# A change to a kernel

A Trainium2 kernel in raw Bass. Each change is traced through the code before it is run; then its result is given, and at the end why.

## The inputs

From the reference program:

~~~python
kernel_name = 'mk_seq_preln_d1_jaxref_r8_9dc5e4'
~~~

The reference program's inputs, by name, type and shape:

~~~text
L0_attn_x: float32 [4, 1024, 128]
L0_attn_Wq: float32 [1024, 128]
L0_attn_Wk: float32 [1024, 128]
L0_attn_Wv: float32 [1024, 128]
L0_attn_Wo: float32 [128, 1024]
L0_attn_bo: float32 [128]
L0_ffn_w_gate: float32 [352, 128]
L0_ffn_w_up: float32 [352, 128]
L0_ffn_w_down: float32 [128, 352]
~~~

## The kernel

This version passes the check below. Parts that the changes do not touch are left out, as marked.

~~~python
import math
from contextlib import ExitStack
import concourse.bass as bass
from concourse import mybir
F32 = mybir.dt.float32
F32R = mybir.dt.float32r
BF16 = mybir.dt.bfloat16
F16 = mybir.dt.float16
U32 = mybir.dt.uint32
ALU = mybir.AluOpType
ACT = mybir.ActivationFunctionType
AX = mybir.AxisListType
P = 128
B, N, DIM = 4, 1024, 128
HEADS, DH = 16, 64
FF = 352
PAIRS = HEADS // 2
NPAIR = B * PAIRS
TILES = B * N // P
TB = N // P
HALF = N // 2
JT = N // P
IT = HALF // P
SLOTS = JT
QB = 16
FFC = [(0, 128), (128, 128), (256, 96)]
SCALE = float(DH) ** -0.5
LN_EPS = 1e-5
SM_EPS = 1e-10
LIFT = 64.0
MAX_UNIT = 1024.0
TINY = 2.0 ** -126
EPS_LIFTED = SM_EPS * math.exp(SCALE * LIFT)
VC = 1 + DH
MAGIC_HALF = 1.5 * 2.0 ** 22
EXPONENT = 0x7F800000
MB, X0, X1 = range(3)
JOBS = [("m", X1, (0, 1), (0, 2), (0, 2)), ("k0", X0, (0, 1), (0, 2), (0, 2)), ("k1", MB, (0, 2), (0, 3), (0, 3)),
        ("q0", X0, (0, 5), (0, 6), (0, 6)), ("t0", X1, (0, 6), (0, 7), None),
        ("m", X1, (1, 1), (1, 2), (1, 2)), ("o0", X0, (1, 1), None, (1, 2)), ("q1", MB, (1, 2), (1, 3), (1, 3)),
        ("t1", X0, (1, 5), (1, 6), None), ("x", MB, (1, 5), (1, 6), None),
        ("g0", MB, (1, 7), (2, 0), (2, 2)), ("h0", MB, (1, 7), (2, 0), None), ("w2", MB, (1, 7), (2, 0), None),
        ("m", X1, (2, 1), (2, 2), (2, 2)), ("o1", X0, (2, 1), None, (2, 2)),
        ("h1", MB, (2, 3), (2, 4), None), ("w0", MB, (2, 3), (2, 4), None),
        ("u0", X1, (2, 5), None, (2, 6)), ("n0", X0, (2, 5), (2, 6), (2, 6)),
        ("g1", MB, (2, 7), (3, 0), (3, 2)), ("d", MB, (2, 6), None, (2, 7)), ("w1", MB, (2, 7), (3, 0), None),
        ("m", X1, (3, 1), (3, 2), (3, 2)), ("u1", X0, (3, 1), None, (3, 2)), ("v0", MB, (3, 3), (3, 4), (3, 4)),
        ("v1", X0, (3, 5), (3, 6), (3, 6)), ("n1", X1, (3, 5), (3, 6), (3, 6))]
ON_PE, ON_ACT, ON_DVE = 2, 3, 4
AT_ROOT, AT_STATS, AT_NORM = (2, 0), (2, 0), (2, 3)
AT_X, AT_X_END = ((2, 6), (3, 2), (3, 4), (3, 6)), ((0, 0), (1, 0))
AT_H_BEGIN, AT_H = ((3, 6),), ((0, 0), (0, 4), (1, 0), (1, 4), (1, 6))
AT_LN_STATS, AT_LN_MEAN, AT_LN = ((1, 0), (1, 4)), (1, 6), ((1, 2), (1, 4), (2, 0), (2, 2))
AT_W = ((1, 0), (1, 0), (1, 4), (1, 6), (1, 6), (1, 6))
AT_W2 = ((2, 2), (2, 2), (2, 4), (2, 6), (2, 6), (2, 6))
W_QUANT = ((5, AT_W), (7, AT_W2), (8, AT_W))
AT_W_LIFT = {AT_W: (1, 5), AT_W2: (2, 5)}
AT_X_LIFT, AT_H_LIFT = (3, 5), (0, 5)
FIRST_FFN = PAIRS + 1
EARLY = (B - 1) * TB
TWOS = EARLY // 2
VALUES = {1: ((0, 0),), 2: ((0, 1),), 3: ((0, 2),), 4: ((1, 0),), 5: ((0, 3),), 6: ((1, 1),), 7: ((1, 2), (1, 3))}
W_TURNS = ((1, 0), (0, 0), (2, 0), (2, 1), (1, 1), (0, 1))
def wait(eng, sem, n):
    if isinstance(n, int) and n <= 0:
        return
    eng.wait_ge(sem, n)
def flags(r):
    return 2 <= r <= NPAIR + 1, 1 <= r <= NPAIR, r < NPAIR
def ffn_two(r, stage):
    at = r - FIRST_FFN - stage
    return at // 2 if at >= 0 and at % 2 == 0 and at // 2 < TWOS else None
def runs(r, n):
    prev, cur, nxt = flags(r)
    name = JOBS[n][0][0]
    if name in "qkv":
        return nxt
    if name in "to":
        return prev
    if name in "xgu":
        return ffn_two(r, 1) is not None
    if name in "hd":
        return ffn_two(r, 2) is not None
    if name == "n":
        return 2 <= r <= 2 * (B - 1) and r % 2 == 0
    if name == "w":
        return r == W_QUANT[int(JOBS[n][0][1])][0]
    return cur if JOBS[n][ON_PE][0] < 3 else nxt
def job_before(r, n):
    for back in range(2):
        if r - back < 0:
            return None
        for m in reversed(range(n if back == 0 else len(JOBS))):
            if JOBS[m][1] == JOBS[n][1] and runs(r - back, m):
                return m, back
    return None
def job_ready(g, r, n):
    def of(r, last=len(JOBS)):
        return sum(1 for m in range(last) if JOBS[m][1] == JOBS[n][1] and runs(r, m))
    return sum(of(a) for a in range(r)) + of(r) * (g - r) + of(r, n + 1)
def has_max(r, k):
    prev, cur, nxt = flags(r)
    return cur if k < 2 else nxt
def job_ahead(r, k, s, bank):
    for back in range(2):
        places = [(JOBS[m][ON_PE], m) for m in range(len(JOBS)) if r >= back and JOBS[m][1] == bank and runs(r - back, m)
                  and (back or JOBS[m][ON_PE] < (k, s))]
        if places:
            place, m = max(places)
            return m, back, (r - back, *place)
    return None
def maxima_ahead(r, k, s):
    for back in range(r + 1):
        for a in reversed(range(8)):
            at = (a // 2, 4 * (a % 2))
            if (back or at <= (k, s)) and has_max(r - back, at[0]):
                return 4 * (4 * (r - back - 1) + at[0] + 2) + 2 * (a % 2), (r - back, *at)
    return None
def jobs_at(engine, r, k, s):
    return [n for n, job in enumerate(JOBS) if job[engine] == (k, s) and runs(r, n)]
def build(nc, x, wq, wk, wv, wo, bo, w_gate, w_up, w_down, out):
    with ExitStack() as ctx:
        def sb(name, shape, dt=F32):
            return ctx.enter_context(nc.sbuf_tensor(name, shape, dt))
        def psum(name, shape):
            return ctx.enter_context(nc.psum_tensor(name, shape, F32))
        def sem(name):
            return ctx.enter_context(nc.semaphore(name))
        ident = sb("ident", [P, P])
        x2 = sb("x2", [P, B, TB, DIM])
        xT = [sb(f"xT_{part}", [P, B, N], F16) for part in ("high", "low")]
        xn = sb("xn", [P, TB, DIM])
        bo_b = sb("bo_b", [P, DIM])
        eps = sb("ln_eps", [P, TB])
        half = sb("minus_half", [P, TB])
        minus = sb("minus_one", [P, TB])
        nmr = sb("minus_mean_rstd", [P, TB])
        var_eps = sb("var_eps", [P, TB])
        stats = sb("stats", [P, TB, 6])
        mv = sb("mv", [P, TB, 2])
        rstd = sb("rstd", [P, TB])
        q_hl = [sb(f"q_hl{n}", [P, N], F16) for n in range(4)]
        q_hm = [sb(f"q_hm{n}", [P, N], F16) for n in range(4)]
        k_hh = [sb(f"k_hh{n}", [P, N], F16) for n in range(4)]
        k_l1 = [sb(f"k_l1{n}", [P, N], F16) for n in range(4)]
        q_parts = [sb(f"q_{part}", [P, N], F16) for part in ("high", "low")]
        k_parts = [sb(f"k_{part}", [P, N], F16) for part in ("high", "low")]
        w_scale = sb("w_scale", [P, 3, PAIRS])
        qk_scale = sb("qk_scale", [P, PAIRS])
        head_top = sb("head_top", [PAIRS, 2])
        head_diag = sb("head_diag", [PAIRS, 2, PAIRS])
        ones_8 = sb("ones_8", [PAIRS, P])
        exp_scale = sb("exp_scale", [P, 2, PAIRS])
        k_inv = sb("k_inv", [P, PAIRS])
        k_scale = sb("k_scale", [P, PAIRS])
        lift = sb("lift", [P, 1])
        w_inv = sb("w_inv", [P, 3, PAIRS])
        wT = [sb(f"wT_{part}", [P, 3, PAIRS, P], F16) for part in ("high", "low")]
        wo_s = sb("wo_s", [P, PAIRS, DIM])
# ... lines 160 to 173 left out
        sm = psum("sm", [P, 4, 512])
# ... lines 175 to 200 left out
        s_hi = sem("hi_made")
        s_lo = sem("lo_made")
        s_dqh = [sem(f"q_high_placed{h}") for h in range(2)]
        s_dql = [sem(f"q_low_placed{h}") for h in range(2)]
# ... lines 205 to 214 left out
        s_mh = sem("max_row_high_made")
        s_mr = sem("max_row_low_made")
        s_md = [sem(f"max_rows_placed{n}") for n in range(2)]
        s_pv = sem("pv_done")
# ... lines 219 to 225 left out
        s_out = sem("out_written")
        w_banks = [st[0], st[1], st[0], st[1], ob, mb[MB]]
        ffn = Ffn(nc, sb, sem, st, sm_banks[0:2], sm_banks[2:4], [ob, mb[MB]], probs, p_low, xn,
                  (stats, mv, var_eps, rstd), (eps, half, minus))
        def output_of(g, q, k):
            pq, pk = (q, k - 2) if k >= 2 else (1 - q, k + 2)
            return 4 * (g - 1) + k - 2, pq, pk // 2, (pk % 2) * IT
        def taken(m, g):
            name, unit = JOBS[m][0], JOBS[m][ON_PE][0]
            c = int(name[1:] or 0)
            if name[0] in "qk":
                return s_lo, 4 * g + (0 if name[0] == "k" else 2) + c + 1
            if name[0] == "v":
                return s_v, 2 * g + c + 1
# ... lines 240 to 249 left out
            if name[0] in ffn.taken:
                return ffn.taken[name[0]], 2 * ffn_two(g, 2 if name[0] == "h" else 1) + c + 1
            return s_mr, 4 * (g - 1) + unit + 2
        x_t = x.rearrange("b (t p) d -> p b t d", p=P)
        out_t = out.rearrange("b (t p) d -> p (b t) d", p=P)
        block = ctx.enter_context(nc.Block())
        def rounds(eng, body):
            def alone(r):
                body(r, r, (r + 1) % 2)
            for r in range(NPAIR + 2):
                alone(r)
        @block.sync
        def _(sp):
# ... lines 263 to 270 left out
            def round_(g, r, q):
                prev, cur, nxt = flags(r)
                def place_max(k):
                    head, half = (k + 1) // 2 % 2, (k + 1) % 2
                    n, u = 2 * (q if k < 3 else 1 - q) + head, (k + 1) % 2
                    wait(sp, s_mr, 4 * (g - 1) + k + 2)
                    for part, rows in enumerate((m_high, m_low)):
                        sp.dma_start(q_hm[n][part:part + 1, half * HALF:(half + 1) * HALF]
                                     .rearrange("a (t i) -> a t i", t=IT), rows[u][:, :]).then_inc(s_md[u], 16)
# ... lines 280 to 283 left out
                if nxt:
                    n = 2 * (1 - q)
                    wait(sp, s_hi, 4 * g + 2)
                    for h in range(2):
                        high = k_parts[0][h * DH:(h + 1) * DH, :]
                        sp.dma_start(k_hh[n + h][0:DH, :], high).then_inc(s_dkh[h], 16)
                        sp.dma_start(k_hh[n + h][DH:P, :], high).then_inc(s_dkh[h], 16)
                    wait(sp, s_lo, 4 * g + 2)
                    for h in range(2):
                        sp.dma_start(k_l1[n + h][DH:P, :], k_parts[1][h * DH:(h + 1) * DH, :]).then_inc(s_dkl[h], 16)
                if cur:
                    place_max(1)
                if nxt:
                    wait(sp, s_hi, 4 * g + 4)
                    for h in range(2):
                        high = q_parts[0][h * DH:(h + 1) * DH, :]
                        sp.dma_start(q_hl[n + h][0:DH, :], high).then_inc(s_dqh[h], 16)
                        if r:
                            sp.dma_start(q_hm[n + h][DH:P, :], high).then_inc(s_dqh[h], 16)
                    wait(sp, s_lo, 4 * g + 4)
                    for h in range(2):
                        sp.dma_start(q_hl[n + h][DH:P, :], q_parts[1][h * DH:(h + 1) * DH, :]).then_inc(s_dql[h], 16)
                if cur:
                    place_max(2)
                if ffn_two(r, 2) is not None:
                    ffn.store(sp, out_t, s_out, x2, ffn_two(r, 2))
                if nxt:
                    place_max(3)
            rounds(sp, round_)
            ffn.sync(sp, out_t, s_out, x2)
        @block.gpsimd
        def _(pool):
            pool.memset(half[:, :], -0.5).then_inc(s_hf, 1)
            pool.memset(minus[:, :], -1.0).then_inc(s_hf, 1)
            pool.memset(eps[:, :], LN_EPS).then_inc(s_hf, 1)
            pool.memset(ident[:, :], 0.0).then_inc(s_id, 1)
            pool.wait_ge(s_id, 1)
            pool.affine_select(out=ident[:, :], in_=ident[:, :], compare_op=ALU.not_equal, fill=1.0,
                               base=0, pattern=[[-1, P]], channel_multiplier=1).then_inc(s_id, 1)
            for n in range(4):
                pool.memset(k_l1[n][0:DH, :].bitcast(F32), 0.0).then_inc(s_kz, 1)
            for n in range(4):
                pool.memset(q_hm[n][0:DH, :].bitcast(F32), 0.0).then_inc(s_qz, 1)
            ffn.constants(pool)
            pool.wait_ge(s_hf, 3)
            def root(b):
                pool.wait_ge(s_dl, 3 * b + 3)
                pool.tensor_tensor(var_eps[:, :], mv[:, :, 1], eps[:, :], ALU.add).then_inc(s_rs, 1)
                pool.wait_ge(s_rs, 4 * b + 1)
                pool.tensor_tensor(rstd[:, :], var_eps[:, :], half[:, :], ALU.pow).then_inc(s_rs, 1)
                pool.tensor_tensor(nmr[:, :], mv[:, :, 0], minus[:, :], ALU.mult).then_inc(s_rs, 1)
                pool.wait_ge(s_rs, 4 * b + 3)
                pool.tensor_tensor(nmr[:, :], nmr[:, :], rstd[:, :], ALU.mult).then_inc(s_rs, 1)
            def bias(b):
                pool.wait_ge(s_xn, 4 * (b + 1))
                pool.tensor_tensor(x2[:, b, :, :], x2[:, b, :, :],
                                   bo_b[:, :].unsqueeze(1).to_broadcast([P, TB, DIM]), ALU.add).then_inc(s_bo, 1)
            root(0)
            def scale_w(m, a, b):
                return pool.tensor_tensor(w_raw[:, m, a:b, :], w_raw[:, m, a:b, :],
                                          w_inv[:, m, a:b].unsqueeze(2).to_broadcast([P, b - a, DIM]), ALU.mult)
            pool.wait_ge(s_vs, 5)
            scale_w(1, 0, 4).then_inc(s_kh, 1)
            scale_w(1, 4, 8).then_inc(s_ws[1], 1)
            pool.wait_ge(s_vs, 9)
            scale_w(2, 0, 8).then_inc(s_ws[2], 1)
            pool.wait_ge(s_wl[3], 16)
            pool.tensor_tensor(wo_s[:, :, :], wo_s[:, :, :], w_scale[:, 2, :].unsqueeze(2).to_broadcast([P, PAIRS, DIM]),
                               ALU.mult).then_inc(s_ws[3], 1)
            pool.wait_ge(s_kz, 4)
            for n in range(4):
                pool.memset(k_l1[n][0:2, :], MAX_UNIT).then_inc(s_k1, 1)
            pool.wait_ge(s_c, 16)
            bias(0)
            def round_(g, r, q):
                prev, cur, nxt = flags(r)
                for k in range(4):
                    for s in range(SLOTS):
                        if cur:
                            wait(pool, s_ex, 32 * (g - 1) + 8 * k + s + 1)
                            low_part(k % 2, s).then_inc(s_lp, 1)
                        if ffn_two(r, 0) is not None and (k, s) == AT_ROOT:
                            ffn.root(pool, ffn_two(r, 0))
                        if 1 <= r < 2 * B - 1 and r % 2 and (k, s) == AT_ROOT:
                            root((r + 1) // 2)
                        if 3 <= r < 2 * B and r % 2 and (k, s) == (3, SLOTS - 1):
                            bias(r // 2)
            def low_part(b, j):
                p = probs[b][:, j, :]
                return pool.tensor_tensor(p_low[b][:, j, :], p, p.bitcast(BF16)[:, 1::2], ALU.subtract)
            rounds(pool, round_)
            ffn.gpsimd(pool)
        @block.tensor
        def _(pe):
            pe.wait_ge(s_id, 2)
            def turn_x(bank, b, c):
                pe.wait_ge(s_xn, 4 * b + 2 * c + 2)
                for t in range(4):
                    last = pe.transpose(bank[:, t * P:(t + 1) * P], xn[:, 4 * c + t, :], ident[:, :])
                return last
            def turn_w(m, h, bank):
                for a in range(4):
                    last = pe.transpose(bank[:, a * P:(a + 1) * P], w_raw[:, m, 4 * h + a, :], ident[:, :])
                last.then_inc(s_wt, 1)
            pe.wait_ge(s_ks, 1)
            pe.transpose(sm_banks[0][0:PAIRS, 0:P], qk_scale[:, :], ident[:, :]).then_inc(s_kt, 1)
            turn_x(mb[X0], 0, 0).then_inc(s_xt, 1)
            pe.wait_ge(s_kh, 1)
            turn_w(1, 0, st[0])
            turn_x(mb[MB], 0, 1).then_inc(s_xt, 1)
            pe.wait_ge(s_ks, 4)
            pe.matmul(sm_banks[0][:, P:P + 2 * PAIRS], ones_8[:, :], head_diag[:, :, :].rearrange("c h a -> c (h a)"),
                      start=True, stop=True).then_inc(s_kt, 1)
            pe.wait_ge(s_ws[0], 1)
            turn_w(0, 0, st[1])
            def turn_rest():
                pe.wait_ge(s_we, 2)
                pe.wait_ge(s_ws[2], 1)
                turn_w(2, 0, st[0])
                turn_w(2, 1, st[1])
                pe.wait_ge(s_ws[1], 1)
                turn_w(1, 1, ob)
                wait(pe, s_lo, 4)
                turn_w(0, 1, mb[MB])
            def of_pair(w, m, g):
                return w[:, m, bass.ds(g % PAIRS, 1), :].rearrange("p a n -> p (a n)")
            def of_batch(x, g, at, n):
                return x[:, bass.ds(g // PAIRS, 1), at:at + n].rearrange("p a n -> p (a n)")
            def job(name, g, r, q, n):
                bank = mb[JOBS[n][1]]
                c = int(name[1:] or 0)
                before = job_before(r, n)
                maxima = maxima_ahead(r, *JOBS[n][ON_PE]) if JOBS[n][1] != MB else None
                if maxima is not None and (before is None or maxima[1] > (r - before[1], *JOBS[before[0]][ON_PE])):
                    wait(pe, s_mx, maxima[0] + 1)
                elif before is not None:
                    wait(pe, *taken(before[0], g - before[1]))
                if r == 0 and name == "v0":
                    pe.wait_ge(s_we, 6)
                if r == 0 and name[0] in "kq":
                    pe.wait_ge(s_xe, c + 1)
                    pe.wait_ge(s_we, 1 + "kq".index(name[0]))
                if name[0] in "qk":
                    for w, a in ((0, 0), (0, 1), (1, 0)):
                        last = pe.matmul(bank[:, :], of_pair(wT[w], "qk".index(name[0]), g), of_batch(xT[a], g, c * HALF, HALF),
                                         start=(w == 0 and a == 0), stop=(w == 1))
                elif name[0] == "v":
                    for t in range(4):
                        for a, w in ((0, 0), (0, 1), (1, 0)):
                            last = pe.matmul(bank[:, t * P:(t + 1) * P], of_batch(xT[a], g, (4 * c + t) * P, P),
                                             of_pair(wT[w], 2, g), start=(w == 0 and a == 0), stop=(a == 1))
                elif name[0] == "t":
                    wait(pe, s_on, 8 * (g - 1) - 2 * (1 - c))
                    for t in range(4):
                        last = pe.transpose(bank[:, t * P:(t + 1) * P], o_n[1 - q][:, 4 * c + t, :], ident[:, :])
                elif name[0] == "o":
                    wait(pe, s_ot, 2 * (g - 2) + c + 1)
                    for t in range(4):
                        last = pe.matmul(bank[:, t * P:(t + 1) * P], oT[:, (4 * c + t) * P:(4 * c + t + 1) * P],
                                         wo_s[:, bass.ds((g - 2) % PAIRS, 1), :].rearrange("p a n -> p (a n)"),
                                         start=True, stop=True)
                elif name[0] == "n":
                    last = turn_x(bank, r // 2, c)
                elif name[0] == "w":
                    last = ffn.turn_weights(pe, bank, c, ident)
                elif name[0] in "xguhd":
                    last = ffn.job(pe, name[0], c, bank, ffn_two(r, 2 if name[0] in "hd" else 1), ident)
                else:
                    unit = JOBS[n][ON_PE][0]
                    wait(pe, s_mx, 4 * (4 * (g - 1) + unit + 2))
                    last = pe.transpose(bank[0:IT, 0:P], negm[(unit + 1) % 2][:, :], ident[:, :])
                last.then_inc(mb_ready[JOBS[n][1]], 1)
            def round_(g, r, q):
                prev, cur, nxt = flags(r)
                if r == 1:
                    pe.wait_ge(s_init, 4)
                    pe.wait_ge(s_k1, 4)
                    pe.wait_ge(s_ws[3], 1)
                for k in range(4):
                    head, half = k // 2, k % 2
                    unit = 4 * (g - 1) + k
                    def scores(d):
                        n = 2 * q + 1 if k < 2 else 2 * (1 - q)
                        h = n % 2
                        if k % 2 == 0 and d == 0:
                            wait(pe, s_dkh[h], 32 * (g + (1 if k else 0)))
                            wait(pe, s_dqh[h], 32 * (g + (1 if k else 0)))
                        earlier = maxima_ahead(r, k, 4 * d - 1)
                        for bank in (X0, X1):
                            last = job_ahead(r, k, 4 * d, bank)
                            if last is not None and (earlier is None or last[2] >= earlier[1]):
                                wait(pe, *taken(last[0], g - last[1]))
                        for a in range(2):
                            pair = 4 * (unit + 2) + 2 * d + a
                            wait(pe, s_mx, pair - 1)
                            t = half * IT + 2 * d + a
                            for h, q_rows in enumerate((q_hl[n], q_hm[n])):
                                rows = slice(h * DH, (h + 1) * DH)
                                last = pe.matmul(sm_banks[2 * (1 - a) + h], q_rows[rows, t * P:(t + 1) * P],
                                                 k_hh[n][rows, h * 512:(h + 1) * 512], start=True, stop=True)
                            last.then_inc(s_sm, 2)
                    for s in range(SLOTS):
                        slot = 8 * k + s
                        if has_max(r, k) and s % 4 == 0:
                            scores(s // 4)
                        if cur:
                            n = 2 * q + head
                            if s == 0:
                                wait(pe, s_md[k % 2], 32 * (2 * (g - 1) + k // 2 + 1))
                                if half == 0:
                                    wait(pe, s_dkl[head], 16 * g)
                                    wait(pe, s_dql[head], 16 * g)
                            wait(pe, s_ex, 32 * (g - 1) + slot - 1)
                            pe.matmul(st[s % 2][:, :], k_hh[n][:, s * P:(s + 1) * P],
                                      q_hl[n][:, half * HALF:(half + 1) * HALF], start=True, stop=False)
                            pe.matmul(st[s % 2][:, :], k_l1[n][:, s * P:(s + 1) * P],
                                      q_hm[n][:, half * HALF:(half + 1) * HALF], start=False, stop=True
                                      ).then_inc(s_st, 1)
                        if prev if k == 0 else cur:
                            pq, ph = (1 - q, 1) if k == 0 else (q, (k - 1) // 2)
                            for low, t in VALUES.get(s, ()):
                                if (low, t) == (0, 0):
                                    wait(pe, s_ob, unit - 1)
                                    wait(pe, s_ex, 8 * unit)
                                    if k == 1:
                                        wait(pe, s_v, 2 * g)
                                if (low, t) == (1, 0):
                                    wait(pe, s_lp, JT * unit)
# ... lines 512 to 537 left out
        def _(act):
            def high_x(b, c, bank):
                nc.scalar.activation(xT[0][:, b, c * HALF:(c + 1) * HALF], bank[:, :], ACT.Copy).then_inc(s_xh, 1)
            def high_w(n):
                m, h = W_TURNS[n]
                act.wait_ge(s_wt, n + 1)
                nc.scalar.activation(wT[0][:, m, 4 * h:4 * h + 4, :].rearrange("p a n -> p (a n)"), w_banks[n][:, :],
                                     ACT.Copy).then_inc(s_wh, 1)
# ... lines 546 to 549 left out
            act.wait_ge(s_xt, 1)
            high_x(0, 0, mb[X0])
            high_w(0)
            act.wait_ge(s_xt, 2)
            high_x(0, 1, mb[MB])
            high_w(1)
            def take(name, g, r, q, m):
# ... lines 557 to 592 left out
            def normed(b, c):
                act.wait_ge(s_rs, 4 * b + 4)
                if c == 0:
                    wait(act, s_xe, 2 * b)
                for t in range(2 * c, 2 * c + 2):
                    last = nc.scalar.activation(xn[:, t, :], x2[:, b, t, :], ACT.Identity, bias=nmr[:, t:t + 1],
                                                scale=rstd[:, t:t + 1])
                last.then_inc(s_xn, 1)
            def out_taken(g, q, k):
                at = output_of(g, q, k)[0]
                wait(act, s_pv, at + 1)
                nc.scalar.activation(o_raw[k % 2][:, :, :].rearrange("p t n -> p (t n)"), ob[:, 0:IT * VC], ACT.Copy
                                     ).then_inc(s_ob, 1)
            def round_(g, r, q):
                prev, cur, nxt = flags(r)
                for k in range(4):
                    unit = 4 * (g - 1) + k
                    for s in range(SLOTS):
                        if s == 0 and (prev if k < 2 else cur):
                            out_taken(g, q, k)
                        if 2 <= r <= 2 * (B - 1) and r % 2 == 0 and (k, s) in AT_LN:
                            normed(r // 2, AT_LN.index((k, s)))
                        ffn.beside_scalar(act, r, (k, s))
                        if ffn_two(r, 0) is not None and (k, s) == AT_NORM:
                            ffn.normed(act, x2, ffn_two(r, 0))
                        for n in jobs_at(ON_ACT, r, k, s):
# ... lines 619 to 635 left out
            def scaled(g, q, k, first):
                at, pq, head, tile = output_of(g, q, k)
                wait(act, s_nr, at + 1)
                for t in range(first, first + 2):
                    last = nc.scalar.activation(o_n[pq][:, tile + t, head * DH:(head + 1) * DH], o_raw[k % 2][:, t, 1:VC],
                                                ACT.Copy, scale=rden[:, k % 2, t:t + 1])
                last.then_inc(s_on, 1)
# ... lines 643 to 645 left out
        def _(dve):
            def ln_stats(b, c):
                if c == 0:
                    dve.wait_ge(s_x[b], 16)
                    wait(dve, s_dl, 3 * b)
                for t in range(4 * c, 4 * c + 4):
                    last = nc.vector.bn_stats(stats[:, t, :], x2[:, b, t, :])
                last.then_inc(s_dl, 1)
            def ln_mean(b):
                dve.wait_ge(s_dl, 3 * b + 2)
                wait(dve, s_xn, 4 * b)
                for t in range(TB):
                    last = nc.vector.bn_aggr(mv[:, t, :], stats[:, t, :])
                last.then_inc(s_dl, 1)
            def ln(b, c):
                if c == 0:
                    dve.wait_ge(s_rs, 2)
                for t in range(2 * c, 2 * c + 2):
                    last = nc.vector.tensor_scalar(xn[:, t, :], x2[:, b, t, :], mv[:, t, 0:1], rstd[:, t:t + 1],
                                                   ALU.subtract, ALU.mult)
                last.then_inc(s_xn, 1)
            def low_x(b, c, bank):
                high = xT[0][:, b, c * HALF:(c + 1) * HALF]
                dve.wait_ge(s_xh, 2 * b + c + 1)
                nc.vector.tensor_tensor(xT[1][:, b, c * HALF:(c + 1) * HALF], bank[:, :], high, ALU.subtract
                                        ).then_inc(s_xe, 1)
# ... lines 672 to 678 left out
            def top(m):
                dve.wait_ge(s_wl[m], 16)
                nc.vector.tensor_reduce(w_inv[:, m, :], w_raw[:, m, :, :], AX.X, ALU.max, apply_absolute_value=True
                                        ).then_inc(s_vs, 1)
# ... lines 683 to 696 left out
            def head_tops():
                dve.wait_ge(s_kt, 1)
                nc.vector.tensor_reduce(head_top[:, :], sm_banks[0][0:PAIRS, 0:P].rearrange("a (h d) -> a h d", h=2),
                                        AX.X, ALU.max).then_inc(s_ks, 1)
                dve.wait_ge(s_ks, 2)
                nc.vector.tensor_scalar(head_top[:, :], head_top[:, :], TINY, None, ALU.max).then_inc(s_ks, 1)
                dve.wait_ge(s_ks, 3)
                nc.vector.tensor_tensor(head_diag[:, :, :], ident[0:PAIRS, 0:PAIRS].unsqueeze(1).to_broadcast([PAIRS, 2, PAIRS]),
                                        head_top[:, :].unsqueeze(2).to_broadcast([PAIRS, 2, PAIRS]), ALU.mult).then_inc(s_ks, 1)
            def head_scales():
                dve.wait_ge(s_kt, 2)
                tops = sm_banks[0][:, P:P + 2 * PAIRS].rearrange("p (h a) -> p h a", h=2)
                nc.vector.tensor_scalar(exp_scale[:, :, :], tops, SCALE, None, ALU.mult).then_inc(s_ks, 1)
                for h in range(2):
                    rows = slice(h * DH, (h + 1) * DH)
                    nc.vector.reciprocal(k_inv[rows, :], tops[rows, h, :]).then_inc(s_ks, 1)
                dve.wait_ge(s_ks, 7)
                nc.vector.tensor_tensor(k_scale[:, :], qk_scale[:, :], k_inv[:, :], ALU.mult).then_inc(s_ks, 1)
            def low_w(n):
                m, h = W_TURNS[n]
                dve.wait_ge(s_wh, n + 1)
                nc.vector.tensor_tensor(wT[1][:, m, 4 * h:4 * h + 4, :].rearrange("p a n -> p (a n)"), w_banks[n][:, :],
                                        wT[0][:, m, 4 * h:4 * h + 4, :].rearrange("p a n -> p (a n)"), ALU.subtract
                                        ).then_inc(s_we, 1)
            dve.wait_ge(s_id, 2)
            head_tops()
            low_x(0, 0, mb[X0])
            low_w(0)
            head_scales()
            low_x(0, 1, mb[MB])
            low_w(1)
            top(2)
            scales(2, 3, 6)
            def take(name, g, r, q, m):
                bank, c = mb[JOBS[m][1]], int(name[1:] or 0)
                cols = slice(c * HALF, (c + 1) * HALF)
                if name[0] == "q":
                    wait(dve, s_hi, 4 * g + 2 + c + 1)
                    for h in range(2 * (1 - c)):
                        wait(dve, s_dql[h], 16 * g)
                    nc.vector.tensor_tensor(q_parts[1][:, cols], bank[:, :], q_parts[0][:, cols], ALU.subtract
                                            ).then_inc(s_lo, 1)
                elif name[0] == "k":
                    wait(dve, s_hi, 4 * g + c + 1)
                    for h in range(2 * (1 - c)):
                        wait(dve, s_dkl[h], 16 * g)
                    nc.vector.scalar_tensor_tensor(out=k_parts[1][:, cols], in0=bank[:, :],
                                                   scalar=k_scale[:, g % PAIRS:g % PAIRS + 1], in1=k_parts[0][:, cols],
                                                   op0=ALU.mult, op1=ALU.subtract).then_inc(s_lo, 1)
                elif name[0] == "m":
                    u, number = (JOBS[m][ON_PE][0] + 1) % 2, 4 * (g - 1) + JOBS[m][ON_PE][0] + 2
                    wait(dve, s_mh, number)
                    nc.vector.scalar_tensor_tensor(out=m_low[u][:, :], in0=bank[0:IT, 0:P], scalar=1.0 / MAX_UNIT,
                                                   in1=m_high[u][:, :], op0=ALU.mult, op1=ALU.subtract).then_inc(s_mr, 1)
                elif name[0] == "v":
                    part = v[1 - q][:, 4 * c:4 * c + 4, :, :]
                    wait(dve, s_vh, 2 * g + c + 1)
                    nc.vector.tensor_tensor(part[:, :, :, 2 + DH:2 + 2 * DH], bank[:, :].rearrange("p (t h d) -> p t h d", t=4, h=2),
                                            part[:, :, :, 2:2 + DH], ALU.subtract).then_inc(s_v, 1)
                elif name[0] == "n":
                    low_x(r // 2, c, bank)
                elif name[0] in "gud":
                    wait(dve, mb_ready[JOBS[m][1]], job_ready(g, r, m))
                    ffn.take_vector(dve, name[0], c, bank, x2, ffn_two(r, 2 if name == "d" else 1))
                elif name[0] == "o":
                    dst = x2[:, bass.ds((g - 2) // PAIRS, 1), 4 * c:4 * c + 4, :].rearrange("p a t d -> p (a t d)")
                    wait(dve, mb_ready[JOBS[m][1]], job_ready(g, r, m))
                    if r <= 2 or r == FIRST_FFN:
                        dve.wait_ge(s_bo, 1 if r <= 2 else B)
                    wait(dve, s_x2, 2 * (g - 2) + c)
                    nc.vector.tensor_tensor(dst, dst, bank[:, :], ALU.add).then_inc(s_x2, 1)
            def reciprocals(g, q, k):
                at = output_of(g, q, k)[0]
                wait(dve, s_ob, at + 1)
                nc.vector.tensor_scalar(den[:, k % 2, :], o_raw[k % 2][:, :, 0], EPS_LIFTED, None, ALU.add).then_inc(s_dn, 1)
                wait(dve, s_dn, at + 1)
                nc.vector.reciprocal(rden[:, k % 2, :], den[:, k % 2, :]).then_inc(s_nr, 1)
            def round_(g, r, q):
                prev, cur, nxt = flags(r)
                for k in range(4):
                    unit = 4 * (g - 1) + k
                    for s in range(SLOTS):
                        if has_max(r, k) and s % 4 < 2:
                            pair = 4 * (unit + 2) + 2 * (s // 4) + s % 4
                            wait(dve, s_sm, 2 * (pair + 1))
                            banks = sm[:, 2 * (1 - s % 4):2 * (1 - s % 4) + 2, :]
                            nc.vector.tensor_reduce(negm[k % 2][:, pair % 4:pair % 4 + 1], banks.rearrange("p a n -> p (a n)"),
                                                    AX.X, ALU.max, negate=True).then_inc(s_mx, 1)
                        if s == 0 and (prev if k < 2 else cur):
                            reciprocals(g, q, k)
                        for n in jobs_at(ON_DVE, r, k, s):
                            take(JOBS[n][0], g, r, q, n)
                        if r == 0 and (k, s) == (3, 3):
                            for n in range(2, 6):
                                low_w(n)
                        if 1 <= r < 2 * B - 1 and r % 2:
                            if (k, s) in AT_LN_STATS:
                                ln_stats((r + 1) // 2, AT_LN_STATS.index((k, s)))
                            if (k, s) == AT_LN_MEAN:
                                ln_mean((r + 1) // 2)
                        for n, (at, places) in enumerate(W_QUANT):
                            for part, place in enumerate(places):
                                if r == at and (k, s) == place:
                                    ffn.quant_weights(dve, n, part)
                        ffn.beside_vector(dve, x2, r, (k, s))
                        if r == NPAIR + 1:
                            if (k, s) == (1, 5):
                                dve.wait_ge(s_x2, 2 * NPAIR - 1)
                                ffn.late_stats(dve, x2, 0)
                            if (k, s) == (2, 3):
                                dve.wait_ge(s_x2, 2 * NPAIR)
                                ffn.late_stats(dve, x2, 1)
                                dve.wait_ge(s_pv, 4 * NPAIR)
                                ffn.late_x(dve, x2, 0)
                            if (k, s) == (3, 1):
                                ffn.late_x(dve, x2, 1)
            rounds(dve, round_)
            ffn.vector(dve, x2)
ALL_BUT_LAST = -1
class Ffn:
    STEPS = 10
    LATE = (TILES - EARLY) // 2
    def __init__(self, nc, sb, sem, st, sm, ob, mb, probs, p_low, xn, ln_small, ln_consts):
        self.nc = nc
        self.gate, self.up, self.turn, self.down = st, sm, ob, mb
        self.wgu = sb("wgu", [P, 6, DIM])
        self.wd = sb("wd", [P, FF])
        self.wguT = sb("wguT", [P, 2, FF])
        self.wdT = sb("wdT", [P, 3, DIM])
        self.eps, self.half, self.minus = ln_consts
        self.spare = sb("spare", [P, 1])
        w = 2 * FF
        small = sb("q_small", [P, 3, 2 * FF // QB])
        self.small = (small[:, 0, :], small[:, 1, :], small[:, 2, :],
                      sb("qv", [P, w])[:, :], sb("qw", [P, w])[:, :])
        self.st1 = sb("stats1", [P, 2, 6])
        self.mv1 = sb("mv1", [P, 2, 2])
        self.ve1 = sb("var_eps1", [P, 2])
        self.rs1 = sb("rstd1", [P, 2])
        self.nm1 = sb("minus_mean_rstd1", [P, 2])
        flat, at = xn[:, :, :].rearrange("p t d -> p (t d)"), FF
        self.th = flat[:, 0:FF]
        self.xq, self.xqT1 = flat[:, at:at + 2 * DIM], flat[:, at + 2 * DIM:at + 4 * DIM]
        flat = self.wgu[:, :, :].rearrange("p c d -> p (c d)")
        self.ha = flat[:, 0:FF]
        self.hq = sb("hidden", [P, 2 * FF])
        self.hT1 = sb("hiddenT", [P, 2, 3, P])
        nb = 2 * FF // QB
        small = self.wd[:, 0:4 * nb].rearrange("p (a n) -> p a n", a=4)
        flat = probs[0][:, :, :].rearrange("p a b -> p (a b)")
        self.big = [(small[:, 0, :], small[:, 2 + n, :], small[:, 1, :],
                     flat[:, n * 2 * FF:(n + 1) * 2 * FF], flat[:, 2 * N:2 * N + 2 * FF]) for n in range(2)]
        self.xqT = flat[:, 3 * N:4 * N]
        flat = probs[1][:, :, :].rearrange("p a b -> p (a b)")
        self.sg, self.ga, *self.h = (flat[:, n * 2 * FF:(n + 1) * 2 * FF].rearrange("p (t n) -> p t n", t=2)
                                     for n in range(4))
        self.hT = flat[:, 3 * N:3 * N + 2 * 3 * P].rearrange("p (t c n) -> p t c n", t=2, c=3)
        flat = p_low[0][:, :, :].rearrange("p a b -> p (a b)").bitcast(F32)
        self.xn = flat[:, 0:N].rearrange("p (t d) -> p t d", t=TB)
        self.g2 = flat[:, N:N + 2 * FF].rearrange("p (t n) -> p t n", t=2)
        self.xc = [self.xqT[:, n * 2 * P:(n + 1) * 2 * P] for n in range(self.LATE)]
        self.st8, self.mv8, self.ve8, self.rs8 = ln_small
        self.s_wz = sem("w_zeroed")
        self.s_wl = sem("ffn_w_loaded")
        self.s_q = sem("quant_step")
        self.s_we = sem("wT_made")
        self.s_st = sem("ln2_stats_step")
        self.s_rt = sem("ln2_root_step")
        self.s_xn = sem("ln2_done")
        self.s_xqT = sem("xqT1_made")
        self.s_th = sem("tanh_made")
        self.s_ha = sem("gate_taken")
        self.s_hm = sem("hidden_made")
        self.s_hT = sem("hT1_made")
        self.s_fin = sem("tile_final")
        self.taken = {"x": self.s_xqT, "g": self.s_ha, "u": self.s_hm, "h": self.s_hT, "d": self.s_fin}
        self.s_xt = sem("late_x_turned")
        self.s_xe = sem("late_xT_made")
        self.s_gu = sem("late_gate_up_ready")
        self.s_si = sem("late_tanh_made")
        self.s_lg = sem("late_gate_taken")
        self.s_h = sem("late_hidden_made")
        self.s_ht = sem("late_h_turned")
        self.s_he = sem("late_hT_made")
        self.s_dn = sem("late_down_ready")
        self.s_lq = sem("late_quantised")
        self.s_lf = sem("late_tile_final")
    def load(self, sp, w_gate, w_up, w_down):
        sp.wait_ge(self.s_wz, 1)
        for n, w in enumerate((w_gate, w_up)):
            sp.dma_start(self.wgu[:, 3 * n:3 * n + 2, :], w[0:2 * P, :].rearrange("(c p) d -> p c d", p=P)
                         ).then_inc(self.s_wl, 16)
            sp.dma_start(self.wgu[0:FF - 2 * P, 3 * n + 2, :], w[2 * P:FF, :]).then_inc(self.s_wl, 16)
        sp.dma_start(self.wd[:, :], w_down).then_inc(self.s_wl, 16)
    def constants(self, pool):
        pool.memset(self.wgu[:, :, :], 0.0).then_inc(self.s_wz, 1)
    def quant(self, dve, scratch, data, width, at, part=None):
        nc, q = self.nc, self.s_q
        nb = width // QB
        amax, scale, inv = (a[:, 0:nb] for a in scratch[0:3])
        v, w = (a[:, 0:width] for a in scratch[3:5])
        def blocks(a):
            return a.rearrange("p (n k) -> p n k", k=QB)
        def spread(a):
            return a.unsqueeze(2).to_broadcast([P, nb, QB])
        if part in (ALL_BUT_LAST, 0):
            nc.vector.tensor_reduce(amax, blocks(data), AX.X, ALU.max, apply_absolute_value=True).then_inc(q, 1)
            dve.wait_ge(q, at + 1)
            nc.vector.tensor_scalar(scale, amax, 1.0 / 6.0, 1e-12, ALU.mult, ALU.max).then_inc(q, 1)
        if part in (ALL_BUT_LAST, 1):
            dve.wait_ge(q, at + 2)
            nc.vector.tensor_scalar(inv, scale, 1.0 + 2.0 ** -23, None, ALU.mult).then_inc(q, 1)
            dve.wait_ge(q, at + 3)
            nc.vector.reciprocal(inv, inv).then_inc(q, 1)
            dve.wait_ge(q, at + 4)
# ... lines 912 to 932 left out
    def lift_steps(self, act, width, at):
        w = self.small[4][:, 0:width]
        act.wait_ge(self.s_q, at + 6)
        self.nc.scalar.activation(w, w, ACT.Copy, scale=MAGIC_HALF).then_inc(self.s_q, 1)
# ... lines 937 to 946 left out
    def quant_weights(self, dve, n, part):
        if n == 0 and part == 0:
            dve.wait_ge(self.s_wl, 16 * 5)
        if part == 0:
            wait(dve, self.s_q, self.STEPS * n)
        w = self.wd[:, :] if n == 2 else self.wgu[:, 3 * n:3 * n + 3, :].rearrange("p c d -> p (c d)")
        self.quant(dve, self.small, w, FF if n == 2 else 3 * DIM, self.STEPS * n, part)
    def turn_weights(self, pe, bank, n, ident):
        pe.wait_ge(self.s_q, self.STEPS * (n + 1))
        for c, (at, m) in enumerate(FFC):
            if n == 2:
                last = pe.transpose(bank[0:m, c * P:(c + 1) * P], self.wd[:, at:at + m], ident[:, :])
            else:
                last = pe.transpose(bank[:, at:at + m], self.wgu[0:m, 3 * n + c, :], ident[0:m, 0:m])
        return last
    def take_weights(self, bank, n):
        nc = self.nc
        if n == 2:
            for c, (at, m) in enumerate(FFC):
                last = nc.scalar.activation(self.wdT[0:m, c, :], bank[0:m, c * P:(c + 1) * P], ACT.Copy)
        else:
            last = nc.scalar.activation(self.wguT[:, n, :], bank[:, 0:FF], ACT.Copy)
        last.then_inc(self.s_we, 1)
    def two(self, x2, n):
        return x2[:, :, :, :].rearrange("p b t d -> p (b t) d")[:, 2 * n:2 * n + 2, :]
    def steps(self, n, hidden):
        return self.STEPS * (3 + hidden) + 2 * self.STEPS * n
    def beside_vector(self, dve, x2, r, here):
        nc = self.nc
        n = ffn_two(r, 1)
        if n is not None:
            for part, place in enumerate(AT_X_END):
                if here == place:
                    self.quant(dve, self.small, self.xq[:, :], 2 * DIM, self.steps(n, False), part + 4)
            for part, place in enumerate(AT_H_BEGIN):
                if here == place:
                    if part == 0:
                        dve.wait_ge(self.s_hm, 2 * n + 2)
                    self.quant(dve, self.small, self.hq[:, :], 2 * FF, self.steps(n, True), part)
        n = ffn_two(r, 2)
        if n is not None:
            for part, place in enumerate(AT_H):
                if here == place:
                    self.quant(dve, self.small, self.hq[:, :], 2 * FF, self.steps(n, True), part + 1)
        n = ffn_two(r, 0)
        if n is not None:
            x = self.two(x2, n)
            if here == AT_STATS:
                for t in range(2):
                    last = nc.vector.bn_stats(self.st1[:, t, :], x[:, t, :])
                last.then_inc(self.s_st, 1)
                dve.wait_ge(self.s_st, 2 * n + 1)
                nc.vector.memset(self.spare[:, :], 0.0)
                for t in range(2):
                    last = nc.vector.bn_aggr(self.mv1[:, t, :], self.st1[:, t, :])
                last.then_inc(self.s_st, 1)
            for part, place in enumerate(AT_X):
                if here == place:
                    if part == 0:
                        dve.wait_ge(self.s_xn, n + 1)
                    self.quant(dve, self.small, self.xq[:, :], 2 * DIM, self.steps(n, False), part)
    def root(self, pool, n):
        pool.wait_ge(self.s_st, 2 * n + 2)
        pool.tensor_tensor(self.ve1[:, :], self.mv1[:, :, 1], self.eps[:, 0:2], ALU.add).then_inc(self.s_rt, 1)
        pool.wait_ge(self.s_rt, 4 * n + 1)
        pool.tensor_tensor(self.rs1[:, :], self.ve1[:, :], self.half[:, 0:2], ALU.pow).then_inc(self.s_rt, 1)
        pool.tensor_tensor(self.nm1[:, :], self.mv1[:, :, 0], self.minus[:, 0:2], ALU.mult).then_inc(self.s_rt, 1)
        pool.wait_ge(self.s_rt, 4 * n + 3)
        pool.tensor_tensor(self.nm1[:, :], self.nm1[:, :], self.rs1[:, :], ALU.mult).then_inc(self.s_rt, 1)
    def normed(self, act, x2, n):
        x = self.two(x2, n)
        act.wait_ge(self.s_rt, 4 * n + 4)
        for t in range(2):
            last = self.nc.scalar.activation(self.xq[:, t * DIM:(t + 1) * DIM], x[:, t, :], ACT.Identity,
                                             bias=self.nm1[:, t:t + 1], scale=self.rs1[:, t:t + 1])
        last.then_inc(self.s_xn, 1)
# ... lines 1023 to 1067 left out
    def store(self, sp, out_t, s_out, x2, n):
        sp.wait_ge(self.s_fin, n + 1)
        sp.dma_start(out_t[:, 2 * n:2 * n + 2, :], self.two(x2, n)).then_inc(s_out, 16)
    def sync(self, sp, out_t, s_out, x2):
        for i in range(self.LATE):
            sp.wait_ge(self.s_lf, 2 * i + 2)
            sp.dma_start(out_t[:, EARLY + 2 * i:EARLY + 2 * i + 2, :], x2[:, B - 1, 2 * i:2 * i + 2, :]).then_inc(s_out, 16)
        sp.wait_ge(s_out, 16 * (TWOS + self.LATE))
    def late_q(self, j):
        return self.STEPS * (3 + 2 * TWOS) + (self.STEPS - 1) * j
    def late_data(self, j):
        if j < 2:
            return self.xn[:, 4 * j:4 * j + 4, :].rearrange("p t d -> p (t d)"), HALF
        return self.h[j % 2][:, :, :].rearrange("p t n -> p (t n)"), 2 * FF
    def end(self, eng, j):
        data, width = self.late_data(j)
        nb = width // QB
        eng.wait_ge(self.s_q, self.late_q(j + 1))
        eng.tensor_tensor(data.rearrange("p (n k) -> p n k", k=QB),
                          self.big[j % 2][3][:, 0:width].rearrange("p (n k) -> p n k", k=QB),
                          self.big[j % 2][1][:, 0:nb].unsqueeze(2).to_broadcast([P, nb, QB]), ALU.mult
                          ).then_inc(self.s_lq, 1)
    def gpsimd(self, pool):
        def root(c):
            n = 4 * TWOS + 2 * c
            tiles = slice(4 * c, 4 * c + 4)
            pool.wait_ge(self.s_st, 2 * TWOS + 2 * c + 2)
            pool.tensor_tensor(self.ve8[:, tiles], self.mv8[:, tiles, 1], self.eps[:, tiles], ALU.add).then_inc(self.s_rt, 1)
            pool.wait_ge(self.s_rt, n + 1)
            pool.tensor_tensor(self.rs8[:, tiles], self.ve8[:, tiles], self.half[:, tiles], ALU.pow).then_inc(self.s_rt, 1)
        def gate(i):
            for t in range(2):
                pool.wait_ge(self.s_si, 6 * i + 3 * t + 3)
                pool.tensor_tensor(self.ga[:, t, :], self.sg[:, t, :], self.g2[:, t, :], ALU.mult).then_inc(self.s_lg, 1)
# ... lines 1102 to 1112 left out
        def turn_x(c):
            pe.wait_ge(self.s_lq, c + 1)
            for t in range(4):
                last = pe.transpose(self.turn[c][:, t * P:(t + 1) * P], self.xn[:, 4 * c + t, :], ident[:, :])
            last.then_inc(self.s_xt, 1)
        def gate_up(i):
            pe.wait_ge(self.s_xe, i // 2 + 1)
            for t in range(2):
                wait(pe, self.s_h, 2 * (i - 1) + t + 1)
                x_t = self.xc[i][:, t * P:(t + 1) * P]
                pe.matmul(self.gate[t][:, 0:FF], x_t, self.wguT[:, 0, :], start=True, stop=True)
                pe.matmul(self.up[t][:, 0:FF], x_t, self.wguT[:, 1, :], start=True, stop=True).then_inc(self.s_gu, 1)
# ... lines 1125 to 1147 left out
        def copy_x(c):
            act.wait_ge(self.s_xt, c + 1)
            nc.scalar.activation(self.xqT[:, c * HALF:(c + 1) * HALF], self.turn[c][:, :], ACT.Copy).then_inc(self.s_xe, 1)
        def tanh(i):
            for t in range(2):
                act.wait_ge(self.s_gu, 2 * i + t + 1)
                wait(act, self.s_lg, 2 * i)
                nc.scalar.activation(self.sg[:, t, :], self.gate[t][:, 0:FF], ACT.Tanh, scale=0.5).then_inc(self.s_si, 1)
                nc.scalar.activation(self.g2[:, t, :], self.gate[t][:, 0:FF], ACT.Copy, scale=0.5).then_inc(self.s_si, 1)
                act.wait_ge(self.s_si, 6 * i + 3 * t + 1)
                nc.scalar.activation(self.sg[:, t, :], self.sg[:, t, :], ACT.Copy, bias=1.0).then_inc(self.s_si, 1)
# ... lines 1159 to 1170 left out
    def late_stats(self, dve, x2, c):
        nc = self.nc
        tiles = range(4 * c, 4 * c + 4)
        for t in tiles:
            last = nc.vector.bn_stats(self.st8[:, t, :], x2[:, B - 1, t, :])
        last.then_inc(self.s_st, 1)
        dve.wait_ge(self.s_st, 2 * TWOS + 2 * c + 1)
        for t in tiles:
            last = nc.vector.bn_aggr(self.mv8[:, t, :], self.st8[:, t, :])
        last.then_inc(self.s_st, 1)
# ... lines 1181 to 1191 left out
        def add(i):
            for t in range(2):
                dve.wait_ge(self.s_dn, 2 * i + t + 1)
                dst = x2[:, B - 1, 2 * i + t, :]
                nc.vector.tensor_tensor(dst, dst, self.down[t][:, 0:DIM], ALU.add).then_inc(self.s_lf, 1)
# ... lines 1197 to 1211 left out
def kernel(L0_attn_x, L0_attn_Wq, L0_attn_Wk, L0_attn_Wv, L0_attn_Wo, L0_attn_bo, L0_ffn_w_gate, L0_ffn_w_up,
# ... lines 1213 to 1228 left out
    aps = [nc.dram_tensor(n, a.shape, mybir.dt.from_np(a.dtype), kind="ExternalInput").ap() for n, a in arrays.items()]
    out = nc.dram_tensor("out", (B, N, DIM), F32, kind="ExternalOutput").ap()
# ... lines 1231 to 1233 left out
~~~

## The check

Each version is built for the chip and then run in the instruction-level simulator with its race detector on. The run must end, and the outputs must be finite and agree with the reference within bounds. A version can fail by a data race, a semaphore race, a deadlock, NaN or inf, wrong values, a read of memory that it has not written, or a refusal by the build. The simulator fills memory that was never written with NaN and refuses most reads of bytes that still belong to an earlier tile.

## Change 1, to the kernel above

~~~diff
--- before.py
+++ after.py
@@ -35,23 +35,22 @@
 MAGIC_HALF = 1.5 * 2.0 ** 22
 EXPONENT = 0x7F800000
 MB, X0, X1 = range(3)
-JOBS = [("m", X1, (0, 1), (0, 2), (0, 2)), ("k0", X0, (0, 1), (0, 2), (0, 2)), ("k1", MB, (0, 2), (0, 3), (0, 3)),
-        ("q0", X0, (0, 5), (0, 6), (0, 6)), ("t0", X1, (0, 6), (0, 7), None),
-        ("m", X1, (1, 1), (1, 2), (1, 2)), ("o0", X0, (1, 1), None, (1, 2)), ("q1", MB, (1, 2), (1, 3), (1, 3)),
-        ("t1", X0, (1, 5), (1, 6), None), ("x", MB, (1, 5), (1, 6), None),
-        ("g0", MB, (1, 7), (2, 0), (2, 2)), ("h0", MB, (1, 7), (2, 0), None), ("w2", MB, (1, 7), (2, 0), None),
-        ("m", X1, (2, 1), (2, 2), (2, 2)), ("o1", X0, (2, 1), None, (2, 2)),
-        ("h1", MB, (2, 3), (2, 4), None), ("w0", MB, (2, 3), (2, 4), None),
-        ("u0", X1, (2, 5), None, (2, 6)), ("n0", X0, (2, 5), (2, 6), (2, 6)),
-        ("g1", MB, (2, 7), (3, 0), (3, 2)), ("d", MB, (2, 6), None, (2, 7)), ("w1", MB, (2, 7), (3, 0), None),
-        ("m", X1, (3, 1), (3, 2), (3, 2)), ("u1", X0, (3, 1), None, (3, 2)), ("v0", MB, (3, 3), (3, 4), (3, 4)),
-        ("v1", X0, (3, 5), (3, 6), (3, 6)), ("n1", X1, (3, 5), (3, 6), (3, 6))]
+JOBS = [("m", MB, (0, 0), (0, 1), (0, 0)), ("k0", X0, (0, 1), (0, 2), (0, 2)), ("k1", MB, (0, 2), (0, 3), (0, 3)),
+        ("q0", MB, (0, 4), (0, 5), (0, 5)), ("q1", X0, (0, 5), (0, 6), (0, 6)),
+        ("m", MB, (1, 0), (1, 1), (1, 0)), ("t0", X1, (1, 1), (1, 2), None), ("x", MB, (1, 3), (1, 4), None),
+        ("o0", X0, (1, 5), None, (1, 6)), ("t1", X1, (1, 5), (1, 6), None), ("h0", MB, (1, 6), (1, 7), None),
+        ("m", MB, (2, 0), (2, 1), (2, 0)), ("g0", X0, (2, 1), (2, 2), (2, 2)), ("h1", X1, (2, 1), (2, 2), None),
+        ("w0", X1, (2, 1), (2, 2), None), ("w2", X1, (2, 1), (2, 2), None), ("u0", X1, (2, 2), None, (2, 3)),
+        ("o1", MB, (2, 3), None, (2, 4)), ("d", X0, (2, 5), None, (2, 6)), ("n0", X0, (2, 5), (2, 6), (2, 6)),
+        ("m", MB, (3, 0), (3, 1), (3, 0)), ("g1", X0, (3, 1), (3, 2), (3, 2)), ("w1", X1, (3, 1), (3, 2), None),
+        ("n1", X1, (3, 1), (3, 2), (3, 2)), ("u1", X1, (3, 2), None, (3, 3)), ("v0", MB, (3, 3), (3, 4), (3, 4)),
+        ("v1", X0, (3, 5), (3, 6), (3, 6))]
 ON_PE, ON_ACT, ON_DVE = 2, 3, 4
-AT_ROOT, AT_STATS, AT_NORM = (2, 0), (2, 0), (2, 3)
-AT_X, AT_X_END = ((2, 6), (3, 2), (3, 4), (3, 6)), ((0, 0), (1, 0))
-AT_H_BEGIN, AT_H = ((3, 6),), ((0, 0), (0, 4), (1, 0), (1, 4), (1, 6))
-AT_LN_STATS, AT_LN_MEAN, AT_LN = ((1, 0), (1, 4)), (1, 6), ((1, 2), (1, 4), (2, 0), (2, 2))
-AT_W = ((1, 0), (1, 0), (1, 4), (1, 6), (1, 6), (1, 6))
+AT_ROOT, AT_STATS, AT_NORM = (2, 3), (2, 2), (2, 5)
+AT_X, AT_X_END = ((2, 7), (3, 2), (3, 3), (3, 6)), ((0, 2), (0, 6))
+AT_H_BEGIN, AT_H = ((3, 6),), ((0, 2), (0, 3), (0, 6), (1, 2), (1, 3))
+AT_LN_STATS, AT_LN_MEAN, AT_LN = ((1, 2), (1, 6)), (1, 7), ((1, 2), (1, 4), (2, 0), (2, 2))
+AT_W = ((1, 2), (1, 2), (1, 4), (1, 6), (1, 6), (1, 6))
 AT_W2 = ((2, 2), (2, 2), (2, 4), (2, 6), (2, 6), (2, 6))
 W_QUANT = ((5, AT_W), (7, AT_W2), (8, AT_W))
 AT_W_LIFT = {AT_W: (1, 5), AT_W2: (2, 5)}
@@ -403,7 +402,7 @@
                 turn_w(2, 1, st[1])
                 pe.wait_ge(s_ws[1], 1)
                 turn_w(1, 1, ob)
-                wait(pe, s_lo, 4)
+                pe.wait_ge(s_mr, 1)
                 turn_w(0, 1, mb[MB])
             def of_pair(w, m, g):
                 return w[:, m, bass.ds(g % PAIRS, 1), :].rearrange("p a n -> p (a n)")
@@ -800,10 +799,10 @@
                                     ffn.quant_weights(dve, n, part)
                         ffn.beside_vector(dve, x2, r, (k, s))
                         if r == NPAIR + 1:
-                            if (k, s) == (1, 5):
+                            if (k, s) == (1, 7):
                                 dve.wait_ge(s_x2, 2 * NPAIR - 1)
                                 ffn.late_stats(dve, x2, 0)
-                            if (k, s) == (2, 3):
+                            if (k, s) == (2, 5):
                                 dve.wait_ge(s_x2, 2 * NPAIR)
                                 ffn.late_stats(dve, x2, 1)
                                 dve.wait_ge(s_pv, 4 * NPAIR)
~~~

### Trace

1. The diff, hunk by hunk.
   - `JOBS`: all four `m` jobs move to MB, with PE at (k,0), ACT at (k,1) and DVE at (k,0). `k1`, `q0`, `h0`, `x`, `v0` and `o1` use MB. `k0`, `q1`, `o0`, `g0`, `g1`, `d`, `n0` and `v1` use X0. `t0`, `t1`, `h1`, `w*`, `u*` and `n1` use X1.
   - Place constants: `AT_ROOT`, `AT_STATS`, `AT_NORM`, `AT_X`, `AT_X_END`, `AT_H`, `AT_LN_STATS`, `AT_LN_MEAN` and `AT_W` move. The lift places stay.
   - `turn_rest`: the wait before `turn_w(0, 1, mb[MB])` becomes `s_mr >= 1`.
   - Round NPAIR+1: the late statistics move to (1,7), and the second half with `late_x(0)` moves to (2,5).

2. Does DVE `m` at (k,0), waiting for `s_mh` from ACT at (k,1), close a cycle? Before the job, DVE runs the maximum of s=0 and `reciprocals`. PE at (k,0) needs `s_mx` for its second pair, which is that first reduction. PE also needs `s_md[k%2]`, which comes from the `m` of unit k-1. ACT at (k,0) needs `s_pv` and `s_st`. PE at (k,1) needs `s_ex` of older slots, `s_ob` from `out_taken`, and for `k0` the maximum of s=0. Nothing printed there needs DVE beyond (k,0), so there is no cycle in the printed lines.

3. `m` data: PE waits for `s_mx >= 4*(4*(g-1)+unit+2)`. For g=1, k=0 that is 8, meaning all maxima of the unit before. The last reduction was at (k-1,5). It transposes `negm[(k+1)%2]`, the buffer of the unit before, while the reductions at (k,0) fill the other. The `m_low` reuse is two units apart, and PE waited for its `s_md` at (k-1,0). This is ordered.

4. List order against PE order: (0,0), (0,1), (0,2), (0,4), (0,5), (1,0), (1,1), (1,3), (1,5), (1,5), (1,6), (2,0), four at (2,1), (2,2), (2,3), two at (2,5), (3,0), three at (3,1), (3,2), (3,3), (3,5). The order is monotone, so `job_before` and `job_ready` see the real sequence. In round 1, `m` follows `v0` of round 0; `q0` waits for `s_lo` 4g+2 from `k1`; `q1` waits for the first maximum of s=4, since `maxima_ahead(r,0,5)` gives base 4(u+2)+2, plus 1. `s_lo` still counts k0, k1, q0, q1 at DVE slots 2, 3, 5 and 6.

5. `turn_rest`: in round 0 the MB jobs are k1, q0 and `m` at (3,0). The number of that `m` is 4*(0-1)+3+2 = 1, so `s_mr >= 1` says DVE has read it, and DVE itself waited for `s_mh`. The call site of `turn_rest` is left out; the wait matches a call after (3,0). DVE `low_w` at (3,3) precedes `v0` at (3,4), and PE `v0` waits for `s_we` 6.

6. Quantisation. X parts 0 to 3 run at (2,7), (3,2), (3,3), (3,6), with the lift at (3,5) between parts 2 and 3. X parts 4 and 5 run at (0,2), (0,6), before `x` at (1,3). H part 0 runs at (3,6), parts 1 and 2 at (0,2), (0,3), the lift at (0,5), parts 3 to 5 at (0,6), (1,2), (1,3), before `h0` at (1,6). The shared `small` scratch never interleaves: stage 1 rounds hold the X end then H part 0, and stage 2 rounds hold the H rest then the new X start at (2,7). Weights: `AT_W` ends at (1,6), before `w0` and `w2` at (2,1); `AT_W2` ends at (2,6), before `w1` at (3,1).

7. LayerNorm places. For r=9, n=0 reads tiles 0 and 1 at (2,2), and `o0` adds them at (1,6). The DVE wait on `s_dn` in `reciprocals` at (2,0) follows that add; the Trainium skill's page "VectorE: DVE Perf Modes" says a same-engine read after write needs such a semaphore or an intervening op. `late_stats` 0 at (1,7) waits for `s_x2` 63, reached by `o0` at (1,6). The second waits for 64, reached by `o1` at (2,4). Both close.

8. Gate and up. `u0` at DVE (2,3) follows `g0` at (2,2). The passing order already had `g1` and `u1` both at (3,2) on DVE, so the immediate sequence through `ha` is not new. `take_vector` and its ACT ordering are left out.

9. Which jobs run in the last round, r = NPAIR+1 = 33? `ffn_two(33, 2)` gives 33-9-2 = 22, so n = 11, below TWOS = 12. So `h0`, `h1` and `d` run, beside t and o. `d` is now PE (2,5) into X0, with DVE reading that bank at (2,6). DVE issues `late_x(dve, x2, 0)` at (2,5), ahead of the `d` take.

10. Who next writes X0? The constructor passes `sm_banks[2:4]` as `ob`, stored as `self.turn`. The late `turn_x(c)` has `pe.wait_ge(self.s_lq, c + 1)` and then transposes into `self.turn[c]`. The definition of `mb` is left out. The job waits fit X0 and X1 being sm banks 2 and 3: `s_mx` is awaited only through the a=0 pair, whose reduction reads banks 2 and 3. X0 as bank 2 is the natural reading.

11. Does `s_lq >= 1` imply that `d` was read? `end(pool, 0)` waits for `s_q` at `late_q(1)`, the nine steps of `late_x(0)`, then increments `s_lq`. Those steps belong to the DVE work of (2,5), before the `d` add of (2,6). So the chain late_x(0), Pool, PE `turn[0]` does not contain the DVE read of `d`. PE order only puts the `d` matmul before the transposes; it says nothing about the reader. `s_fin` is awaited in printed code by the SP store, and the printed late `turn_x` does not wait for it.

12. Was this ordered before? Formerly X0's last job was `o1`, read at (2,2) ahead of `late_x(0)` at (2,3). `d` was in MB, which is `down[1]`, written only after the late gate and hidden chain. Moving `d` to X0 removes that cover. If X0 were bank 3, `turn[1]` would follow `late_x(1)` at (3,1), after `d`, and the access would be ordered. The start of the late `tensor` body is partly left out, so an unseen wait remains possible. The skill's PSUM page calls for a guard by bank and quadrant.

13. Weighing: the core schedule, counts and scratch use close. The open place is the final round, where PE's late transpose into sm bank 2 and DVE's read of the last `d` in X0 have no printed edge between them. The forecast is a data race on that PSUM bank, with reservations over the unseen bank map and late PE opening.

Verdict before the run: it fails with a data race (chance of passing: 40 in 100).

### Result

The version failed with a data race.

~~~text
PsumBankConflict: PSUM bank conflict (core 0): PE WRITE(sm) and the earlier DVE READ(sm) both use PSUM bank 4, partitions 0-31, and nothing orders them: the earlier instruction is DVE instruction #1651 and engine PE is only synchronized with DVE instructions through #1650.
Prior Instruction I-32200 : DVE TensorTensor wait:S[mb_ready1]>=167 out=[dt.float32@x2_set+2816:[[4096, 128], [1, 256]]] in=[dt.float32@x2_set+2816:[[4096, 128], [1, 256]], dt.float32@sm_set+1024:[[2048, 128], [1, 256]]] op=AluOpType.add  update:S[tile_final]++1
Current Instruction I-24185 :  PE Matmult wait:S[late_quantised]>=1 out=[dt.float32@sm_set+1024:[[2048, 128], [1, 128]]] in=[dt.float32@ident_set:[[128, 128], [1, 128]], dt.float32@p_low0_set:[[2048, 128], [1, 128]]] start_tensor_calc=True stop_tensor_calc=True is_transpose=True tile_size=(128, 128) tile_position=(0, 0) 
~~~

## Trying a fix

Steps 11 and 12 found this: PE's late transpose, waiting for `late_quantised` 1, is synchronized with DVE only through #1650, while `d`'s add is #1651, in bank 4. The block moved to `(2, 5)` must issue `late_x(dve, x2, 0)` after that add; the existing semaphore chain then covers it.

~~~diff
--- before.py
+++ after.py
@@ -803,5 +803,5 @@
                                 dve.wait_ge(s_x2, 2 * NPAIR - 1)
                                 ffn.late_stats(dve, x2, 0)
-                            if (k, s) == (2, 5):
+                            if (k, s) == (2, 6):
                                 dve.wait_ge(s_x2, 2 * NPAIR)
                                 ffn.late_stats(dve, x2, 1)
~~~

At (2,6) `jobs_at` runs first, so DVE reads the last `d` before `late_x`; Pool's `s_lq` and hence PE follow it. No semaphore count or buffer changes, and `late_x(1)` stays later at (3,1). `d` needs nothing from the late statistics, so no new cycle appears in the printed lines. For X1, the last `h1` read is likely covered by the `d` matmul's left-out wait. A hidden fault in the late phases is the remaining risk. Chance of passing: 88 in 100.

The patched version passed the check.

The run confirms that no other fault shows in the check once `late_x(0)` comes after the `d` take; nothing was run on a chip. The patch cures the fault. The try says that the block "must issue" `late_x(dve, x2, 0)` after the add; that is one cure and not the only one, since a PE wait for the last `d` take's increment of `s_fin` before the late transpose would order the pair too. The patch gives up the change's (2,5) place: the second late statistics and `late_x(0)` move one slot later, behind `d`. That `h1`'s read is covered by the `d` matmul's wait was a guess at left-out lines, and no run tested it alone.

## Why change 1 failed

Two engines on one PSUM bank and quadrant need an order, as the Trainium skill's PSUM page says; a wait on a chain whose last DVE instruction comes before the read gives none. Before the change, X0's last reader, `o1`, stood ahead of `late_x(0)`. That page says that the hardware does not arbitrate and that colliding readers mostly get wrong data. A chip would be harmed whenever the two overlap; the overlap itself was not run.

The trace in hindsight. The forecast was right; steps 9 to 12 decided it.

Step 5 is false where it says "In round 0 the MB jobs are k1, q0 and `m` at (3,0)": `v0` at (3,3) is also MB and runs then, so there are four. The number 1 for `s_mr` stands.

Step 2 is false where it says that PE's second pair at (k,0) needs the first reduction of that slot. With a=1 the wait is `pair - 1` = 4*(unit+2), a count already reached by the last reduction of the unit before, at (k-1,5); the reduction at (k,0) raises the count one further. Its conclusion that this wait closes no cycle stands.

Step 10 rested on the left-out definition of `mb`. The message settles it: both accesses start at sm+1024, which is the third of the four `sm` banks, index 2. The doubt in step 12 about an unseen wait in the late PE body is settled too: nothing ordered the pair. Steps 8 and 11 leaned on left-out parts of `take_vector` and `late_x`; the patched version's pass fits both.

To carry over. When a job moves to another PSUM bank, find the next writer of that bank, in the rounds and in the tail after the last round. If it is on another engine than the moved job's reader, check that it waits, directly or through a chain, for that read or for an instruction that the reader's engine completes after it.
